# A change to a kernel

A Trainium2 kernel in raw Bass. Each change is traced through the code before it is run; then its result is given, and at the end why.

## The inputs

From the reference program:

~~~python
kernel_name = 'mk_flamingo_gated_d2_seqx_r4_698d0b'
~~~

The reference program's inputs, by name, type and shape:

~~~text
x: float32 [32, 112, 256]
ctx_768: float32 [32, 375, 192]
g_xattn: float32 [2]
g_ffn: float32 [2]
L0_xattn_Wq: float32 [256, 256]
L0_xattn_Wk: float32 [256, 192]
L0_xattn_Wv: float32 [256, 192]
L0_xattn_Wo: float32 [256, 256]
L0_xattn_bo: float32 [256]
L0_ffn_W: float32 [256, 256]
L0_ffn_b: float32 [256]
L0_ffn_lora_down: float32 [4, 100]
L0_ffn_lora_up: float32 [50, 4]
L0_ffn_down_aux: float32 [100, 256]
L0_ffn_up_aux: float32 [256, 50]
L1_xattn_Wq: float32 [256, 256]
L1_xattn_bq: float32 [256]
L1_xattn_Wk: float32 [192, 256]
L1_xattn_bk: float32 [256]
L1_xattn_Wv: float32 [192, 256]
L1_xattn_bv: float32 [256]
L1_ffn_W_qkv: float32 [256, 768]
L1_ffn_b_qkv: float32 [768]
L1_ffn_W_gate: float32 [256, 8]
L1_ffn_b_gate: float32 [8]
L1_ffn_W_experts: float32 [8, 256, 256]
L1_ffn_b_experts: float32 [8, 256]
~~~

## The kernel

This version passes the check below. Parts that the changes do not touch are left out, as marked.

~~~python
import math
from contextlib import ExitStack
import concourse.bass as bass
from concourse import mybir
F32 = mybir.dt.float32
F16 = mybir.dt.float16
U32 = mybir.dt.uint32
ALU = mybir.AluOpType
ACT = mybir.ActivationFunctionType
AX = mybir.AxisListType
P = 128
SX = 16.0
SW = 256.0
SM = 1024.0
# ... lines 15 to 25 left out
    def __init__(self, sem, steps, by=1):
        self.sem, self.steps, self.by = sem, steps.split(), by
    def after(self, step, b):
        return b * (self.by * len(self.steps)) + self.by * (self.steps.index(step) + 1)
def first(b):
    return isinstance(b, int) and b == 0
def past(b):
    return not (isinstance(b, int) and b < 0)
def flamingo_kernel(nc, x, ctx_T, ctx_n, consts, consts16, k_init, gates, b_lin, w_lin, lora_downT, down_aux, lora_upT, up_auxT,
                    w_l1v, w_l1qT, w_l1kT, last_l1q, w_qk, w_vg, w_exp, last_rows, rows_init, sums_init, tab_init, pads, out):
    NB, LQ, D = x.shape
    _, LKP, NKC, DN = ctx_n.shape
    LK = LKP * NKC
# ... lines 39 to 50 left out
    NW = D + 2
    with ExitStack() as ctx:
        def sb(name, shape, dt=F32):
            return ctx.enter_context(nc.sbuf_tensor(name, shape, dt))
# ... lines 55 to 58 left out
        def sem(name):
            return ctx.enter_context(nc.semaphore(name))
        quad = ctx.enter_context(nc.psum_tensor("quad", [P, 4, 512], F32))
        bankD, bankC, bankB, bankE = (ctx.enter_context(nc.psum_tensor(f"bank{n}", [P, 512], F32)) for n in "DCBE")
        cst = sb("cst", list(consts.shape))
        ident = cst[:, 0:P]
# ... lines 65 to 71 left out
        sel2 = c16[:, LQ:5 * LQ].rearrange("p (i k) -> p i k", i=4)
        sel0 = c16[:, 5 * LQ:5 * LQ + 2 * LKP].rearrange("p (j k) -> p j k", j=2)
        c0 = 5 * LQ + 2 * LKP
# ... lines 75 to 94 left out
        last = sb("last", [P, NR])
# ... lines 96 to 107 left out
        kc0 = sb("kc0", [P, 2, LK], F16)
        kcA, kcB, kcm = (sb(n, [P, LK], F16) for n in ("kcA", "kcB", "kcm"))
        ctn = sb("ctn", [LKP, NKC, DN])
        k_hi, k_lo = pair("k", [P, KD, LK])
        v0_hi, v0_lo = pair("v0", [LKP, NKC, H0, HD0 + 1])
# ... lines 113 to 121 left out
        q_hi, q_lo = pair("q", [P, KD, LQ])
        mx0, m0h = sb("mx0", [LQ, P]), sb("m0h", [P, LQ], F16)
        p0T = sb("p0T", [LKP, 2, NKC, 2, LQ])
        p0_hi, p0_lo = pair("p0", [LKP, 2, NKC, 2, P])
        rec0, o0 = sb("rec0", [LQ, H0]), sb("o0", [LQ, D])
        oT_hi, oT_lo = pair("oT", [P, KD, LQ])
        qp_hi, qp_lo = pair("qp", [P, KD, LQ])
        mx1, m1h = sb("mx1", [LQ, 1]), sb("m1h", [P, LQ], F16)
        p1T = sb("p1T", [LKP, NKC, LQ])
        z = sb("z", [P, KD, LQ])
        rr1 = sb("rr1", [LQ, 1])
        q2_hi, q2_lo = pair("q2", [P, KD, 2, LQ])
# ... lines 134 to 139 left out
        mx2, m2h = sb("mx2", [LQ, P]), sb("m2h", [P, LQ], F16)
# ... lines 141 to 147 left out
        rows = sb("rows", [LQ, 2, NW])
        row_hi = rows[:, 0, 0:D // 2].bitcast(F16)
        row_lo = rows[:, 0, D // 2:D].bitcast(F16)
        row_c, row_id = rows[:, :, D], rows[:, :, D + 1].bitcast(U32)
        x3b = sb("x3b", [LQ, D])
        tab = sb("tab", [1, 2, 2, E])
        key, best, hot, prod = sb("key", [1, 2, E]), sb("best", [1, 2]), sb("hot", [1, 2, E]), sb("prod", [1, 2, 2, E])
        picked = sb("picked", [1, 4 * PICKS], U32)
        total, totf = sb("total", [1, E], U32), sb("totf", [1, E])
        SETS = 1 + RING
        tin = [sb(f"tin{n}", [LQ, 2, NW]) for n in range(SETS)]
# ... lines 159 to 164 stand in the diff
        gates_s = chain("gates_s", "tanh scaled")
        gated_s = chain("gated_s", "wo b_o wf wv wvg")
        blin_s = chain("blin_s", "scaled half packed")
        lora_s = chain("lora_s", "ps1 t1 ps2 t2 less_last ps added")
        l1q_s = chain("l1q_s", "less_last")
        A_s = chain("A_s", "ps hi lo")
        wk_s, wv_s, wqo_s = (chain(n + "_s", "hi lo") for n in ("wk", "wv0", "wqo"))
        wf_s, wqk_s, wvg_s = (chain(n + "_s", "less_last hi lo") for n in ("wf", "wqk", "wvg"))
        wex_s = [chain(f"wex{j}_s", "less_last hi lo") for j in range(NG)]
# ... lines 174 to 178 left out
        ctT = [chain(f"ctT{n}", "hi lo") for n in range(2)]
        kps = chain("kps", "ps hi lo")
        vps = chain("vps", "ps hi lo")
        ln = [chain(f"ln{n}", "stats mean_var var_eps rstd shift xn") for n in range(4)]
        xTs = [chain(f"xT{n}s", "ps hi lo") for n in range(4)]
        qs = chain("qs", "ps hi lo")
        sh0 = [chain(f"sh0_{g}", "ps max") for g in range(2)]
        mt0 = chain("mt0", "ps copy")
        st0 = [chain(f"st0_{g}", "ps exp hi lo") for g in range(2)]
        pv0 = chain("pv0", "ps recip norm")
        ot_s = chain("ot_s", "ps hi lo")
        wo_s = chain("wo_s", "ps x1")
        f0_s = chain("f0_s", "ps x2")
        qps = chain("qps", "ps first hi lo")
        sh1 = chain("sh1", "ps max")
        mt1 = chain("mt1", "ps copy")
        st1 = chain("st1", "ps exp")
        zs = chain("zs", "ps copy")
        o1_s = chain("o1_s", "ps recip x3")
        qk_s = chain("qk_s", "ps qhi khi qlo klo")
        vg_s = chain("vg_s", "ps v lo max negmax exp")
# ... lines 200 to 204 left out
        row_s = chain("row_s", "hi lo")
# ... lines 206 to 209 left out
        total_s, padded = chain("total_s", "copy whole"), sem("padded")
        tin_in = [chain(f"tin{n}_in", "k0 k1", DMA) for n in range(SETS)]
        tT_s = [chain(f"tT{n}_s", "ps copy") for n in range(SETS)]
# ... lines 213 to 217 left out
        mt2 = chain("mt2", "ps copy")
        st2 = [chain(f"st2_{g}", ("ps exp hi lo", "exp hi lo")[g]) for g in range(2)]
# ... lines 220 to 254 left out
        def _(sp):
            def load_ctx_T(b):
                if past(b - 1):
                    sp.wait_ge(ctT[0].sem, ctT[0].after("lo", b - 1))
                    sp.wait_ge(ctT[1].sem, ctT[1].after("lo", b - 1))
# ... lines 260 to 262 left out
                    sp.wait_ge(zs.sem, zs.after("ps", c - 1))
# ... lines 264 to 272 left out
            def fetch_held(b):
# ... lines 274 to 276 left out
                if past(b - 1):
                    sp.wait_ge(st1.sem, st1.after("ps", b - 1))
                sp.dma_start(kc0[:], hold[b, :, 0:2, :]).then_inc(fetched.sem, DMA)
                sp.dma_start(kcA[0:64, :], hold[b, 0:64, 2, :]).then_inc(fetched.sem, DMA)
                sp.dma_start(kcA[64:P - 1, :], hold[b, 65:P, 2, :]).then_inc(fetched.sem, DMA)
                sp.dma_start(kcB[0:64, :], hold[b, 0:64, 2, :]).then_inc(fetched.sem, DMA)
                sp.dma_start(kcm[32:33, :], hold[b, 64:65, 2, :]).then_inc(fetched.sem, DMA)
            def hold_context(a):
                sp.wait_ge(ctT[0].sem, ctT[0].after("lo", a))
                sp.wait_ge(ctT[1].sem, ctT[1].after("lo", a))
# ... lines 287 to 290 left out
            def twin_rows(d):
                if dense(d):
                    return
                sp.wait_ge(row_s.sem, row_s.after("lo", d))
                sp.dma_start(rows[:, 1, 0:D], rows[:, 0, 0:D]).then_inc(twin_s.sem, DMA)
# ... lines 296 to 313 left out
            def pad_regions(d):
                if not isinstance(d, int) or d != NS - 1:
                    return
                sp.wait_ge(total_s.sem, total_s.after("copy", 0))
# ... lines 318 to 329 left out
            sp.dma_start(rows[:], rows_init).then_inc(tables_in, DMA)
# ... lines 331 to 333 left out
            for n, t in enumerate((kcA, kcB, kcm)):
# ... lines 335 to 347 left out
            def body(a, b, c, d, e, f, t, more):
                A, B, C, DD, EE, FF = (v is not None for v in (a, b, c, d, e, f))
                for tile in t[0:1]: load_tile(*tile)
                if B: load_x0(b)
                if C: fetch_held(c)
                if C: load_ctx_n(c)
# ... lines 354 to 357 left out
                if EE: pad_regions(e)
# ... lines 359 to 372 left out
        def _(pe):
            mm = pe.matmul
            def group(o, terms):
                for n, (w, m) in enumerate(terms):
                    last = mm(o, w, m, start=(n == 0), stop=(n == len(terms) - 1))
                return last
            def three(wh, wl, mh, ml):
                return [(wh, mh), (wh, ml), (wl, mh)]
            def lora_1(b):
                if first(b):
                    pe.wait_ge(lora_in, 4 * DMA)
                    mm(bankE[0:RANK, 0:D], ldT[:], dax[:], start=True, stop=True).then_inc(lora_s.sem, 1)
            def lora_2(b):
                if first(b):
                    pe.wait_ge(lora_s.sem, lora_s.after("t1", 0))
                    mm(bankE[0:UDIM, 0:D], luT[:], t1[:], start=True, stop=True).then_inc(lora_s.sem, 1)
            def lora_3(b):
                if first(b):
                    pe.wait_ge(lora_s.sem, lora_s.after("less_last", 0))
                    for c in range(KD):
                        end = mm(bankD[:, c * D:(c + 1) * D], t2d[:, c * P:(c + 1) * P], uaT[:], start=True, stop=True)
                    end.then_inc(lora_s.sem, 1)
            def layer1_A(a):
                if first(a):
                    pe.wait_ge(layer1_in, 4 * DMA)
                    pe.wait_ge(l1q_s.sem, l1q_s.after("less_last", 0))
                    for m in range(KD):
                        last = group(bankC[:, m * DN:(m + 1) * DN], [(l1q[:, c, m * P:(m + 1) * P], l1k[:, c, :]) for c in range(KD)])
                    last.then_inc(A_s.sem, 1)
            def kv_terms(w, cols, keys, stationary_w):
                wh, wl = lin_hi[:, w, :, cols], lin_lo[:, w, :, cols]
                xh, xl, xs = kvA[:, 0, keys], kvA[:, 1, keys], kvA[:, 2, keys]
                terms = [(wh[:, 0], xh), (wh[:, 0], xl), (wl[:, 0], xh), (wh[:, 1], xs), (wl[:, 1], xs)]
                return terms if stationary_w else [(m, w) for w, m in terms]
            def project_k(a):
                if first(a):
                    pe.wait_ge(filled, FILLED)
                    pe.wait_ge(wk_s.sem, wk_s.after("lo", 0))
                pe.wait_ge(ctT[0].sem, ctT[0].after("lo", a))
                pe.wait_ge(ctT[1].sem, ctT[1].after("lo", a))
                if past(a - 1):
                    pe.wait_ge(st0[0].sem, st0[0].after("exp", a - 1))
                for m in range(KD):
                    last = group(quad[:, m, 0:LK], kv_terms(WK, slice(m * P, (m + 1) * P), slice(0, LK), True))
                last.then_inc(kps.sem, 1)
            def project_v(a):
                if first(a):
                    pe.wait_ge(wv_s.sem, wv_s.after("lo", 0))
                if past(a - 1):
                    pe.wait_ge(st0[1].sem, st0[1].after("exp", a - 1))
                for c in range(NKC):
                    last = group(quad[0:LKP, 2 + c // 2, c % 2 * D:(c % 2 + 1) * D],
                                 kv_terms(WV, slice(0, D), slice(c * LKP, (c + 1) * LKP), False))
                last.then_inc(vps.sem, 1)
            def norm_T(n, b, bank, free, step, fb):
# ... lines 428 to 430 left out
                    pe.wait_ge(A_s.sem, A_s.after("lo", 0))
# ... lines 432 to 436 left out
                for c in range(KD):
                    last = pe.transpose(bank[:, c * LQ:(c + 1) * LQ], xn[n][:, c * P:(c + 1) * P], ident[0:LQ, 0:LQ])
                last.then_inc(xTs[n].sem, 1)
            def project_q(b):
                if first(b):
                    pe.wait_ge(wqo_s.sem, wqo_s.after("lo", 0))
                pe.wait_ge(xTs[0].sem, xTs[0].after("lo", b))
                h, l = xT[0]
                for m in range(KD):
                    cols = slice(m * P, (m + 1) * P)
                    last = group(bankB[:, m * LQ:(m + 1) * LQ], [t for c in range(KD) for t in three(
                        lin_hi[:, WQ, c, cols], lin_lo[:, WQ, c, cols], h[:, c, :], l[:, c, :])])
                last.then_inc(qs.sem, 1)
# ... lines 450 to 459 stand in the diff
                        last.then_inc(sh0[h // 2].sem, 1)
            def max0_T(b):
                pe.wait_ge(sh0[0].sem, sh0[0].after("max", b))
                pe.wait_ge(sh0[1].sem, sh0[1].after("max", b))
# ... lines 464 to 480 stand in the diff
                pe.wait_ge(st0[1].sem, st0[1].after("lo", b))
                for h in range(H0):
                    last = group(bankB[:, h * (HD0 + 1):(h + 1) * (HD0 + 1)], [t for c in range(NKC) for t in three(
                        p0_hi[:, h % 2, c, h // 2, :], p0_lo[:, h % 2, c, h // 2, :], v0_hi[:, c, h, :], v0_lo[:, c, h, :])])
                last.then_inc(pv0.sem, 1)
            def out0_T(b):
                pe.wait_ge(pv0.sem, pv0.after("norm", b))
                for c in range(KD):
                    last = pe.transpose(bankB[:, c * LQ:(c + 1) * LQ], o0[:, c * P:(c + 1) * P], ident[0:LQ, 0:LQ])
                last.then_inc(ot_s.sem, 1)
            def project_o(b):
                if first(b):
                    pe.wait_ge(blin_s.sem, blin_s.after("packed", 0))
                pe.wait_ge(ot_s.sem, ot_s.after("lo", b))
                group(bankB[0:LQ, 0:D], [t for c in range(KD) for t in three(
                    oT_hi[:, c, :], oT_lo[:, c, :], lin_hi[:, WO, c, :], lin_lo[:, WO, c, :])] + [(ones16, b_o[:])]).then_inc(wo_s.sem, 1)
            def ffn0(c_):
                if first(c_):
                    pe.wait_ge(wf_s.sem, wf_s.after("lo", 0))
                pe.wait_ge(xTs[1].sem, xTs[1].after("lo", c_))
                h, l = xT[1]
                group(bankC[0:LQ, 0:D], [t for c in range(KD) for t in three(
                    h[:, c, :], l[:, c, :], lin_hi[:, WF, c, :], lin_lo[:, WF, c, :])]).then_inc(f0_s.sem, 1)
            def query_keys(c_):
                if first(c_):
                    pe.wait_ge(A_s.sem, A_s.after("lo", 0))
                pe.wait_ge(xTs[2].sem, xTs[2].after("lo", c_))
                h, l = xT[2]
                for m in range(KD):
                    cols = slice(m * P, (m + 1) * P)
                    last = group(bankC[:, m * LQ:(m + 1) * LQ], [t for c in range(KD) for t in three(
                        A_hi[:, c, cols], A_lo[:, c, cols], h[:, c, :], l[:, c, :])])
                last.then_inc(qps.sem, 1)
            def scores1(c_):
                pe.wait_ge(qps.sem, qps.after("lo", c_))
                pe.wait_ge(fetched.sem, fetched.after("m", c_))
# ... lines 517 to 530 stand in the diff
                pe.wait_ge(cn_in.sem, cn_in.after("c", c_))
                for m in range(KD):
                    last = group(bankC[:, m * LQ:(m + 1) * LQ],
                                 [(ctn[:, c, m * P:(m + 1) * P], p1T[:, c, :]) for c in range(NKC)])
                last.then_inc(zs.sem, 1)
            def out1(c_):
                if first(c_):
                    pe.wait_ge(gated_s.sem, gated_s.after("wv", 0))
                pe.wait_ge(zs.sem, zs.after("copy", c_))
                group(bankC[0:LQ, 0:D + 1], [(z[:, c, :], wv1[:, c, :]) for c in range(KD)]).then_inc(o1_s.sem, 1)
            def project_qk(d):
                if first(d):
                    pe.wait_ge(wqk_s.sem, wqk_s.after("lo", 0))
                pe.wait_ge(xTs[3].sem, xTs[3].after("lo", d))
                h, l = xT[3]
                for m in range(4):
                    cols = slice(m * P, (m + 1) * P)
                    last = group(bankD[:, m * LQ:(m + 1) * LQ], [t for c in range(KD) for t in three(
                        wqk_hi[:, c, cols], wqk_lo[:, c, cols], h[:, c, :], l[:, c, :])])
                last.then_inc(qk_s.sem, 1)
            def project_vg(d):
                if first(d):
                    pe.wait_ge(wvg_s.sem, wvg_s.after("lo", 0))
                pe.wait_ge(xTs[3].sem, xTs[3].after("lo", d))
# ... lines 555 to 564 left out
                group(bankE[0:LQ, 0:NVG], [t for c in range(KD) for t in three(
                    h[:, c, :], l[:, c, :], wvg_hi[:, c, :], wvg_lo[:, c, :])]).then_inc(vg_s.sem, 1)
            def scores2(d, a, b):
                pe.wait_ge(qk_s.sem, qk_s.after("khi", d))
                if a is not None:
                    pe.wait_ge(kps.sem, kps.after("lo", a))
                    pe.wait_ge(vps.sem, vps.after("lo", a))
                elif b is not None:
                    pe.wait_ge(st0[0].sem, st0[0].after("exp", b))
                    pe.wait_ge(st0[1].sem, st0[1].after("exp", b))
                else:
                    pe.wait_ge(st2[1].sem, st2[1].after("exp", d - 1))
                for i in range(4):
                    for n in range(4):
                        r = slice(32 * n, 32 * n + 32)
                        last = mm(quad[0:LQ, n, i * LQ:(i + 1) * LQ], q2_hi[r, i // 2, i % 2, :], k2_hi[r, i // 2, :],
                                  start=True, stop=True)
                last.then_inc(sh2.sem, 1)
            def max2_T(d):
                pe.wait_ge(sh2.sem, sh2.after("max_b", d))
# ... lines 585 to 602 stand in the diff
                    return
                if first(d):
                    pe.wait_ge(tables_in, 4 * DMA)
                pe.wait_ge(gate_s.sem, gate_s.after("eq", d))
                if past(d - 1):
                    pe.wait_ge(sums_s.sem, sums_s.after("second", d - 1))
                group(ranks, [(from_here, eq[:, 0, :]), (from_here, eq[:, 1, :]), (one16, sums[:])]).then_inc(rank_s.sem, 1)
            after_dense = {LOOPED - 1: NS, LOOPED + 1: NS + 1, LOOPED + 3: NS + 2, LOOPED + 6: NS + 3}
# ... lines 611 to 635 left out
            def tile_y(n, u, s):
                if first(s):
                    for j in range(NG):
                        pe.wait_ge(wex_s[j].sem, wex_s[j].after("lo", 0))
                pe.wait_ge(tT_s[n].sem, tT_s[n].after("copy", u))
                for k, e in enumerate(chosen[n]):
                    last = group(tile_bank(s)[0:LQ, k * D:(k + 1) * D],
# ... lines 643 to 645 left out
            def experts(j, d):
                if not dense(d):
                    return
                if j == 0:
                    pe.wait_ge(vg_s.sem, vg_s.after("exp", d))
# ... lines 651 to 653 left out
                cols = slice(2 * j, 2 * j + 2)
                group(bankE[0:LQ, 0:2 * D], [t for c in range(KD) for t in three(
                    h[:, c, :], l[:, c, :], wex_hi[:, c, cols].rearrange("p e n -> p (e n)"),
                    wex_lo[:, c, cols].rearrange("p e n -> p (e n)"))]).then_inc(moe[j].sem, 1)
            def values2(d):
                pe.wait_ge(st2[0].sem, st2[0].after("lo", d))
                pe.wait_ge(st2[1].sem, st2[1].after("lo", d))
                pe.wait_ge(vg_s.sem, vg_s.after("lo", d))
                pe.wait_ge(mt2.sem, mt2.after("copy", d))
                for h in range(H1):
                    c, n, s = h // 8, h % 8 // 2, h % 2
                    last = group(bankD[:, h * (HD1 + 1):(h + 1) * (HD1 + 1)], three(
                        p2_hi[:, n, 2 * c + s, :], p2_lo[:, n, 2 * c + s, :], v2_hi[:, h, :], v2_lo[:, h, :]))
                last.then_inc(pv2.sem, 1)
            def body(a, b, c, d, e, f, t):
                A, B, C, DD, EE, FF = (v is not None for v in (a, b, c, d, e, f))
                if DD: sums1(d)
                if EE: experts(1, e)
                for tile in t[0:1]: tile_experts(*tile)
                if B: norm_T(0, b, bankB, wo_s, "x1", b - 1)
                if DD: out1(d)
                if EE: max2_T(e)
# ... lines 676 to 681 stand in the diff
                for tile in t[0:1]: tile_T(*tile)
                if B: scores0(b)
                if C: ffn0(c)
                if B: lora_3(b)
                for tile in t[0:1]: tile_y(*tile)
# ... lines 687 to 694 stand in the diff
                if DD: norm_T(3, d, bankD, pv2, "norm", d - 1)
                if C: norm_T(2, c, bankC, f0_s, "x2", c)
                if A: project_v(a)
                if C: query_keys(c)
                for tile in t[2:3]: tile_experts(*tile)
                if DD: project_vg(d)
                if B: values0(b)
                if C: scores1(c)
                for tile in t[2:3]: tile_T(*tile)
                if DD: project_qk(d)
                if C: max1_T(c)
                if B: out0_T(b)
                if A: lora_1(a)
                if B: layer1_A(b)
# ... lines 709 to 714 stand in the diff
            iterations(pe, body)
        @block.scalar
        def _(act):
            act.wait_ge(gates_in, DMA)
            act.activation(th[:], gate_in[:], ACT.Tanh).then_inc(gates_s.sem, 1)
            act.wait_ge(gates_s.sem, gates_s.after("tanh", 0))
            act.activation(ths[:], th[:, 3:4], ACT.Copy, scale=1 / (SX * SW)).then_inc(gates_s.sem, 1)
            act.wait_ge(filled, FILLED)
# ... lines 723 to 745 left out
            def A_hi_copy(a):
                if first(a):
                    act.wait_ge(A_s.sem, A_s.after("ps", 0))
                    act.activation(A_hi[:], bankC[:].rearrange("p (k n) -> p k n", k=KD), ACT.Copy, scale=SW).then_inc(A_s.sem, 1)
# ... lines 750 to 756 left out
            def hi(ch, step, b, dst, src, scale, free, fstep, fb):
                act.wait_ge(ch.sem, ch.after(step, b))
                if past(fb):
                    act.wait_ge(free.sem, free.after(fstep, fb))
                act.activation(dst, src, ACT.Copy, scale=scale).then_inc(ch.sem, 1)
            def cols(bank, k, w, rows=P):
                return bank[0:rows, 0:k * w].rearrange("p (k w) -> p k w", k=k)
# ... lines 764 to 766 left out
                    act.wait_ge(ctT[1].sem, ctT[1].after("lo", a - 1))
                act.activation(kvs[64:P, :], ctf[64:P, 1, :], ACT.Copy, scale=SX).then_inc(ctT[1].sem, 1)
            def keys_hi(a):
                hi(kps, "ps", a, k_hi[:], quad[:, 0:2, 0:LK], 1 / SW, st0[1], "ps", a - 1)
            def values_copy(a):
                hi(vps, "ps", a, v0_hi[:].rearrange("p c h e -> p (c h) e")[:, :, 0:HD0],
                   quad[0:LKP, 2:4, :].rearrange("p n (w e) -> p (n w) e", e=HD0)[:, 0:NKC * H0, :], 1 / SW, pv0, "ps",
                   a - 1)
            def max0_copy(b):
                hi(mt0, "ps", b, m0h[:], bankB[:, 0:LQ], 1 / SM, st0[1], "ps", b - 1)
            def exp0(g, b):
                act.wait_ge(st0[g].sem, st0[g].after("ps", b))
                if past(b - 1):
                    act.wait_ge(st0[g].sem, st0[g].after("lo", b - 1))
                cs = (slice(0, 2), slice(2, 3))[g]
                act.activation(p0T[:, :, cs].rearrange("p r c j q -> p r (c j q)"), quad[0:LKP, 2 * g:2 * g + 2, 0:(4, 2)[g] * LQ],
                               ACT.Exp, scale=HD0 ** -0.5 / SX ** 2).then_inc(st0[g].sem, 1)
            def probs0_hi(g, b):
                act.wait_ge(st0[g].sem, st0[g].after("exp", b))
                if past(b - 1):
                    act.wait_ge(pv0.sem, pv0.after("ps", b - 1))
                cs = (slice(0, 2), slice(2, 3))[g]
                act.activation(p0_hi[:, :, cs, :, 0:LQ].rearrange("p r c j q -> p r (c j) q"),
                               p0T[:, :, cs].rearrange("p r c j q -> p r (c j) q"), ACT.Copy).then_inc(st0[g].sem, 1)
            def out0_hi(b):
                hi(ot_s, "ps", b, oT_hi[:], cols(bankB, KD, LQ), SX, wo_s, "ps", b - 1)
            def qp_first(c):
                act.wait_ge(qps.sem, qps.after("ps", c))
                if past(c - 1):
# ... lines 796 to 802 stand in the diff
                    act.wait_ge(zs.sem, zs.after("ps", c - 1))
                act.activation(p1T[:], cols(bankC, NKC, LQ, LKP), ACT.Exp, scale=SX ** -2).then_inc(st1.sem, 1)
            def sums1_copy(c):
                hi(zs, "ps", c, z[:], cols(bankC, KD, LQ), 1.0, o1_s, "ps", c - 1)
            def qk_hi(d):
                act.wait_ge(qk_s.sem, qk_s.after("ps", d))
                if past(d - 1):
                    act.wait_ge(st2[0].sem, st2[0].after("ps", d - 1))
                for s in range(2):
                    last = act.activation(q2_hi[:, :, s, :], cols(bankD, KD, LQ), ACT.Identity, scale=parity[:, s:s + 1])
# ... lines 813 to 816 left out
                act.wait_ge(vg_s.sem, vg_s.after("ps", d))
                if past(d - 1):
                    act.wait_ge(pv2.sem, pv2.after("ps", d - 1))
# ... lines 820 to 828 left out
            def max2_copy(d):
                hi(mt2, "ps", d, m2h[:], bankD[:, 0:LQ], 1 / SM, st2[0], "ps", d - 1)
            def exp2(g, d):
                act.wait_ge(st2[0].sem, st2[0].after("ps", d))
                if past(d - 1):
                    act.wait_ge(st2[g].sem, st2[g].after("lo", d - 1))
                act.activation(p2T[:, 2 * g:2 * g + 2].rearrange("p n i q -> p n (i q)"),
                               quad[0:LQ, 2 * g:2 * g + 2, 0:4 * LQ], ACT.Exp, scale=HD1 ** -0.5 / SX ** 2)\
                    .then_inc(st2[g].sem, 1)
            def probs2_hi(g, d):
                act.wait_ge(st2[g].sem, st2[g].after("exp", d))
                if past(d - 1):
                    act.wait_ge(pv2.sem, pv2.after("ps", d - 1))
                act.activation(p2_hi[:, 2 * g:2 * g + 2, :, 0:LQ], p2T[:, 2 * g:2 * g + 2], ACT.Copy).then_inc(st2[g].sem, 1)
            def tile_copy(n, u, s):
                act.wait_ge(tT_s[n].sem, tT_s[n].after("ps", u))
                if past(u - 1):
                    act.wait_ge(ty_s[n].sem, ty_s[n].after("ps", u - 1))
# ... lines 847 to 849 left out
                act.wait_ge(ty_s[n].sem, ty_s[n].after("ps", u))
# ... lines 851 to 859 left out
                act.wait_ge(moe[j].sem, moe[j].after("ps", d))
# ... lines 861 to 875 left out
                    act.wait_ge(xTs[n].sem, xTs[n].after("ps", b - 1))
                    if n == 3 and not dense(b - 1):
                        act.wait_ge(row_s.sem, row_s.after("lo", b - 1))
                w = D if n == 0 else D - 1
                act.activation(xn[n][:, 0:w], src[:, 0:w], ACT.Identity, bias=ln_sh[n][:], scale=ln_rs[n][:]).then_inc(ln[n].sem, 1)
            def xT_hi(n, b, bank, free, fstep, fb=None):
                hi(xTs[n], "ps", b, xT[n][0][:], cols(bank, KD, LQ), 1.0 if n == 3 else SX, free, fstep, b - 1 if fb is None else fb)
            def body(a, b, c, d, e, f, t):
                A, B, C, DD, EE, FF = (v is not None for v in (a, b, c, d, e, f))
# ... lines 885 to 887 left out
                if EE: weigh_experts(1, e)
                if C: A_hi_copy(c)
                if B: xT_hi(0, b, bankB, qs, "ps")
                if EE: max2_copy(e)
                if C: wex_hi_copy(3, c)
                if A: wk_hi(a)
                if EE: weigh_experts(2, e)
                if C: normalise(1, x1, c)
                if EE: exp2(0, e)
                if EE: weigh_experts(3, e)
                if B: hi(qs, "ps", b, q_hi[:], cols(bankB, KD, LQ), 1 / SW, st0[1], "ps", b - 1)
                if EE: exp2(1, e)
                if C: xT_hi(1, c, bankC, f0_s, "ps")
                for tile in t[0:1]: tile_copy(*tile)
                if B: lora_t2(b)
                if EE: probs2_hi(1, e)
                if DD: wqk_hi_copy(d)
                if EE: probs2_hi(0, e)
# ... lines 906 to 915 left out
                if C: normalise(2, x2, c)
                if B: probs0_hi(1, b)
                if C: xT_hi(2, c, bankC, qps, "ps")
# ... lines 919 to 921 left out
                if C: wex_hi_copy(1, c)
                if DD: wex_hi_copy(0, d)
                for tile in t[1:2]: tile_out(*tile)
                if C: qp_first(c)
                if C: hi(qps, "first", c, qp_hi[:], cols(bankC, KD, LQ), 1 / SW, st1, "ps", c - 1)
# ... lines 927 to 930 left out
                if C: max1_copy(c)
# ... lines 932 to 934 left out
                if C: exp1(c)
# ... lines 936 to 939 left out
        def _(dve):
            ts, stt, tt = dve.tensor_scalar, dve.scalar_tensor_tensor, dve.tensor_tensor
            def weights_lo(ch, dst, src, dst_hi):
                dve.wait_ge(ch.sem, ch.after("hi", 0))
# ... lines 944 to 955 left out
                    dve.wait_ge(lora_s.sem, lora_s.after("ps", 0))
# ... lines 957 to 961 left out
            def A_lower(a):
                if first(a):
                    weights_lo(A_s, A_lo[:], bankC[:].rearrange("p (k n) -> p k n", k=KD), A_hi[:])
# ... lines 965 to 981 left out
            def cols(bank, k, w, rows=P):
                return bank[0:rows, 0:k * w].rearrange("p (k w) -> p k w", k=k)
            def lo(ch, b, dst, src, scale, dst_hi, free, fstep, fb):
                dve.wait_ge(ch.sem, ch.after("hi", b))
# ... lines 986 to 997 left out
            def ctxT_lo(n, a):
# ... lines 999 to 1001 left out
                lo(ctT[n], a, kvA[:, 1 + n, :], ctf[:, n, :], SX, (kvA[:, 0, :], kvs[:])[n], vps, "ps", a - 1)
            def keys_lo(a):
                lo(kps, a, k_lo[:], quad[:, 0:2, 0:LK], 1 / SW, k_hi[:], st0[1], "ps", a - 1)
            def max0(g, b):
                dve.wait_ge(sh0[g].sem, sh0[g].after("ps", b))
                if past(b - 1):
                    dve.wait_ge(mt0.sem, mt0.after("ps", b - 1))
                dve.tensor_reduce(mx0[:].rearrange("p (r j) -> p r j", r=2)[:, :, g], quad[0:LQ, 2 * g:2 * g + 2, 0:LK],
                                  AX.X, ALU.max).then_inc(sh0[g].sem, 1)
            def values_lo(a):
                lo(vps, a, v0_lo[:].rearrange("p c h e -> p (c h) e")[:, :, 0:HD0],
                   quad[0:LKP, 2:4, :].rearrange("p n (w e) -> p (n w) e", e=HD0)[:, 0:NKC * H0, :], 1 / SW,
                   v0_hi[:].rearrange("p c h e -> p (c h) e")[:, :, 0:HD0], pv0, "ps", a - 1)
            def probs0_lo(g, b):
                dve.wait_ge(st0[g].sem, st0[g].after("hi", b))
                if past(b - 1):
                    dve.wait_ge(pv0.sem, pv0.after("ps", b - 1))
                cs = (slice(0, 2), slice(2, 3))[g]
# ... lines 1020 to 1024 left out
                dve.wait_ge(pv0.sem, pv0.after("ps", b))
# ... lines 1026 to 1030 left out
                    dve.wait_ge(ot_s.sem, ot_s.after("ps", b - 1))
# ... lines 1032 to 1048 left out
            def max1(c):
                dve.wait_ge(sh1.sem, sh1.after("ps", c))
                if past(c - 1):
                    dve.wait_ge(mt1.sem, mt1.after("ps", c - 1))
                dve.tensor_reduce(mx1[:], bankC[0:LQ, 0:LK], AX.X, ALU.max).then_inc(sh1.sem, 1)
            def recip1(c):
                dve.wait_ge(o1_s.sem, o1_s.after("ps", c))
                dve.reciprocal(rr1[:], bankC[0:LQ, D:D + 1]).then_inc(o1_s.sem, 1)
            def q2_lower(d):
                dve.wait_ge(qk_s.sem, qk_s.after("khi", d))
                if past(d - 1):
                    dve.wait_ge(st2[0].sem, st2[0].after("ps", d - 1))
                for s in range(2):
                    last = stt(q2_lo[:, :, s, :], cols(bankD, KD, LQ), parity[:, s:s + 1], q2_hi[:, :, s, :], ALU.mult,
                               ALU.subtract)
                last.then_inc(qk_s.sem, 1)
            def k2_lower(d):
                dve.wait_ge(qk_s.sem, qk_s.after("khi", d))
                if past(d - 1):
                    dve.wait_ge(st2[0].sem, st2[0].after("ps", d - 1))
# ... lines 1069 to 1073 left out
                    dve.wait_ge(pv2.sem, pv2.after("ps", d - 1))
                stt(v2_lo[:, :, 0:HD1], bankE[0:LQ, 0:D].rearrange("p (h e) -> p h e", h=H1), 1 / SW, v2_hi[:, :, 0:HD1],
                    ALU.mult, ALU.subtract).then_inc(vg_s.sem, 1)
            def probs2_lo(g, d):
                dve.wait_ge(st2[g].sem, st2[g].after("hi", d))
                if past(d - 1):
                    dve.wait_ge(pv2.sem, pv2.after("ps", d - 1))
                tt(p2_lo[:, 2 * g:2 * g + 2, :, 0:LQ].rearrange("p n i q -> p (n i) q"),
                   p2T[:, 2 * g:2 * g + 2].rearrange("p n i q -> p (n i) q"),
                   p2_hi[:, 2 * g:2 * g + 2, :, 0:LQ].rearrange("p n i q -> p (n i) q"), ALU.subtract).then_inc(st2[g].sem, 1)
            def gate_logit_max(d):
                dve.wait_ge(vg_s.sem, vg_s.after("lo", d))
# ... lines 1086 to 1088 left out
            def gate_neg(d):
                dve.wait_ge(vg_s.sem, vg_s.after("max", d))
                if past(d - 1):
                    dve.wait_ge(vg_s.sem, vg_s.after("exp", d - 1))
                ts(ng[:], mg[:], -1 / (SX * SW), None, ALU.mult).then_inc(vg_s.sem, 1)
            def gate_max(d):
                dve.wait_ge(vg_s.sem, vg_s.after("exp", d))
# ... lines 1096 to 1112 left out
            def gate_recip(d):
                dve.wait_ge(vg_s.sem, vg_s.after("exp", d))
# ... lines 1115 to 1122 left out
                dve.wait_ge(rank_s.sem, rank_s.after("ps", d))
# ... lines 1124 to 1174 left out
            def max2(g, d):
                dve.wait_ge(sh2.sem, sh2.after("ps", d))
                if past(d - 1):
                    dve.wait_ge(mt2.sem, mt2.after("ps", d - 1))
                dve.tensor_reduce(mx2[:].rearrange("p (n w) -> p n w", n=4)[:, 2 * g:2 * g + 2, 0:4],
                                  quad[0:LQ, 2 * g:2 * g + 2, 0:4 * LQ].rearrange("p n (i k) -> p n i k", i=4),
# ... lines 1181 to 1183 left out
                dve.wait_ge(pv2.sem, pv2.after("ps", d))
# ... lines 1185 to 1195 left out
            def body(a, b, c, d, e, f, t):
                A, B, C, DD, EE, FF = (v is not None for v in (a, b, c, d, e, f))
                if FF: wqk_lo_half(f)
                if DD: probs0_lo(0, d)
                if EE: xT_lo(2, e, bankC, qps, "ps")
                if FF: xT_lo(3, f, bankD, *read_xT3(f - 1))
                if C: mean_var(0, c)
                if DD: probs0_lo(1, d)
                if C: keys_lo(c)
                if EE: lo(qps, e, qp_lo[:], cols(bankC, KD, LQ), 1 / SW, qp_hi[:], st1, "ps", e - 1)
# ... lines 1206 to 1210 left out
                if EE: max1(e)
# ... lines 1212 to 1216 left out
                if C: values_lo(c)
# ... lines 1218 to 1220 left out
                if EE: wex_lo_half(1, e)
# ... lines 1222 to 1233 left out
                if C: xT_lo(0, c, bankB, qs, "ps")
# ... lines 1235 to 1237 left out
                if EE: recip1(e)
                if FF: looped(f, pick_take)
                if FF: pick_rest(f)
                if EE: residual(o1_s, "x3", e, x3, bankC, x2, None, None, 3)
                if EE: stats(3, x3, o1_s, "x3", e)
                if FF: wex_lo_half(2, f)
                if C: bias_o(c)
                if C: lo(qs, c, q_lo[:], cols(bankB, KD, LQ), 1 / SW, q_hi[:], st0[1], "ps", c - 1)
                if EE: mean_var(3, e)
                if DD: xT_lo(1, d, bankC, f0_s, "ps")
                if C: max0(0, c)
                if C: max0(1, c)
                if DD: residual(f0_s, "x2", d, x2, bankC, x1, o1_s, "x3", 2)
# ... lines 1251 to 1253 left out
                if C: lora_add(c)
# ... lines 1255 to 1266 left out
        def _(pool):
# ... lines 1268 to 1273 left out
            pool.memset(m1h[:], 0.0).then_inc(filled, 1)
# ... lines 1275 to 1330 left out
            def less_wex(j, b):
                if first(b):
                    pool.wait_ge(experts_in, 2 * DMA)
                    es = slice(2 * j, 2 * j + 2)
# ... lines 1335 to 1350 left out
                pool.wait_ge(rank_s.sem, rank_s.after("ps", d))
# ... lines 1352 to 1370 left out
            def split_rows(d):
# ... lines 1372 to 1378 left out
                pool.wait_ge(row_s.sem, row_s.after("hi", d))
                pool.tensor_tensor(row_lo, xn[3][:], row_hi, ALU.subtract).then_inc(row_s.sem, 1)
            def spread_rows(d):
# ... lines 1382 to 1389 left out
                for k in range(2):
                    pool.indirect_dma_start(sorted_rows, bass.IndirectOffsetOnAxis(pos[:, k:k + 1], 0), rows[:, k, :], None)\
# ... lines 1392 to 1435 left out
            def ctxT_hi(a):
                pool.wait_ge(ct_in.sem, ct_in.after("c", a))
                if past(a - 1):
                    pool.wait_ge(held.sem, held.after("c", a - 1))
                    pool.wait_ge(vps.sem, vps.after("ps", a - 1))
                pool.nop(nofuse=True)
                pool.tensor_scalar(kvA[:, 0, :], ctf[:, 0, :], SX, 0.0, ALU.mult, ALU.add).then_inc(ctT[0].sem, 1)
            def add_experts(j, b):
# ... lines 1444 to 1450 left out
                for n, step in enumerate(("even", "odd")):
# ... lines 1452 to 1465 left out
            def body(a, b, c, d, e, f, t):
                A, B, C, DD, EE, FF = (v is not None for v in (a, b, c, d, e, f))
                if EE: add_experts(1, e)
# ... lines 1469 to 1472 left out
                if C: less_wex(1, c)
                if B: gate_wf(b)
                if C: rstd(2, c)
                if B: less_l1q(b)
                if C: less_wvg(c)
# ... lines 1478 to 1482 left out
                if EE: add_experts(2, e)
# ... lines 1484 to 1487 left out
                if C: less_wqk(c)
# ... lines 1489 to 1491 left out
                if C: less_wex(2, c)
                if DD: gate_weights(d)
                if EE: add_experts(3, e)
                if DD: next_ids(d)
                for tile in t[1:2]: add_tile(1, *tile)
                if EE: finish(e)
# ... lines 1498 to 1509 left out
def kernel(x, ctx_768, g_xattn, g_ffn, L0_xattn_Wq, L0_xattn_Wk, L0_xattn_Wv, L0_xattn_Wo, L0_xattn_bo, L0_ffn_W,
# ... lines 1511 to 1517 left out
    B, LQ, D = x.shape
    LK, DK = ctx_768.shape[1:]
    T = 128
    def rows(w):
        return w.reshape(-1, T, w.shape[1]).transpose(1, 0, 2)
    def dup(w):
        return rows(np.concatenate([w[:DK], w[T:DK]], axis=0))
# ... lines 1525 to 1539 left out
    LKP = LK // 3
    ones16 = np.zeros((T, LQ), np.float16)
    ones16[0:2] = 16.0
    sel2 = np.zeros((T, 4, LQ), np.float16)
    sel0 = np.zeros((T, 2, LKP), np.float16)
    for i in range(4):
        sel2[i::32, i] = -1024.0
    sel2[4::32] = -1024.0
    for j in range(2):
        sel0[j::64, j] = -1024.0
    sel0[2::64] = -1024.0
# ... lines 1551 to 1554 left out
    consts16 = np.concatenate([ones16, sel2.reshape(T, -1), sel0.reshape(T, -1), route16.reshape(T, -1)], axis=1)
# ... lines 1556 to 1571 left out
    last_l1q = a["l1q"][D - 1].copy()
# ... lines 1573 to 1585 left out
    arrays = {
# ... lines 1587 to 1590 left out
        "w_lin": f(np.stack([dup(a["wk"].T), dup(a["wv"].T), rows(a["wq"].T), rows(a["wo"].T), rows(a["wf"].T)], axis=1)),
        "lora_downT": f(np.asarray(L0_ffn_lora_down).T), "down_aux": f(L0_ffn_down_aux),
        "lora_upT": f(np.asarray(L0_ffn_lora_up).T), "up_auxT": f(np.asarray(L0_ffn_up_aux).T),
        "w_l1v": f(rows(l1v)),
        "w_l1qT": f(rows(a["l1q"].T)),
        "w_l1kT": f(rows(l1kT)),
        "last_l1q": f(last_l1q.reshape(2, T).T[:, :, None]),
        "w_qk": f(rows(a["wqkv"][:, :2 * D])),
        "w_vg": f(rows(np.concatenate([a["wqkv"][:, 2 * D:], a["wg"]], axis=1))),
# ... lines 1600 to 1610 left out
~~~

## The check

Each version is built for the chip and then run in the instruction-level simulator with its race detector on. The run must end, and the outputs must be finite and agree with the reference within bounds. A version can fail by a data race, a semaphore race, a deadlock, NaN or inf, wrong values, a read of memory that it has not written, or a refusal by the build. The simulator fills memory that was never written with NaN and refuses most reads of bytes that still belong to an earlier tile. The race detector takes semaphore waits and drains, with what follows from them, as order. Queue order serves between TensorE's matmuls and transposes, except in the row-tile case below; on another engine it does not order a compute instruction's write after an earlier compute instruction's read, whatever the distance. It also counts as data races, when nothing orders them, two engines on one PSUM bank and 32-partition quadrant, reads included; two matmuls from different row tiles of one tiling mode into one bank and quadrant; and two Pool instructions in which different Q7 cores both read or both write the same 16 partitions, the cores being counted from each operand's start partition. A wait on an engine's compute instruction covers its earlier compute instructions. Most reads of SBUF or PSUM bytes last written under another tensor's name are refused, padding included.

## Change 1, to the kernel above

~~~diff
--- before.py
+++ after.py
@@ -159,6 +159,7 @@
         tT = [sb(f"tT{n}", [P, 2, 2 * KD, LQ], F16) for n in range(SETS)]
         ty = [sb(f"ty{n}", [LQ, 2, D]) for n in range(SETS)]
         ranks = bankE[0:LQ, 0:E]
+        max1_row = bankC[0:1, 384:384 + LQ]
         gates_in, consts_in, keys_in, wk_in, wv_in, linear_in, wf_in, lora_in, layer1_in, ffn1_in, experts_in = (sem(n + "_in") for n in (
             "gates", "consts", "keys", "wk", "wv", "linear", "wf", "lora", "layer1", "ffn1", "experts"))
         filled = sem("filled")
@@ -450,10 +451,11 @@
             def scores0(b):
                 pe.wait_ge(qs.sem, qs.after("hi", b))
                 pe.wait_ge(kps.sem, kps.after("lo", b))
-                pe.wait_ge(vps.sem, vps.after("lo", b))
-                if past(b - 3):
-                    pe.wait_ge(st2[1].sem, st2[1].after("exp", b - 3))
                 for h in range(H0):
+                    if h == 2:
+                        pe.wait_ge(vps.sem, vps.after("lo", b))
+                    if h % 2 == 0 and past(b - 3):
+                        pe.wait_ge(st2[h // 2].sem, st2[h // 2].after("exp", b - 3))
                     r, c = slice(h % 2 * HD0, h % 2 * HD0 + HD0), h // 2
                     last = mm(quad[0:LQ, h, 0:LK], q_hi[r, c, :], k_hi[r, c, :], start=True, stop=True)
                     if h % 2:
@@ -464,17 +466,25 @@
                 pe.wait_ge(qs.sem, qs.after("lo", b))
                 pe.transpose(bankB[:, 0:LQ], mx0[:], ident[0:LQ, 0:LQ]).then_inc(mt0.sem, 1)
             def scores0_T(g, b):
-                pe.wait_ge(mt0.sem, mt0.after("copy", b))
                 for c in ((0, 1), (2,))[g]:
                     keys = slice(c * LKP, (c + 1) * LKP)
                     for j in range(2):
-                        for n in range(4):
+                        for n in range(3):
                             for r in range(2):
                                 rows = slice(64 * r, 64 * r + 64)
-                                w = (k_hi[rows, j, keys], k_lo[rows, j, keys], k_hi[rows, j, keys], sel0[rows, j, :])[n]
-                                m = (q_hi[rows, j, :], q_hi[rows, j, :], q_lo[rows, j, :], m0h[rows, :])[n]
+                                w = (k_hi[rows, j, keys], k_lo[rows, j, keys], k_hi[rows, j, keys])[n]
+                                m = (q_hi[rows, j, :], q_hi[rows, j, :], q_lo[rows, j, :])[n]
                                 o = (c % 2 * 2 + j) * LQ
-                                last = mm(quad[0:LKP, 2 * g + r, o:o + LQ], w, m, start=(n == 0), stop=(n == 3))
+                                mm(quad[0:LKP, 2 * g + r, o:o + LQ], w, m, start=(c % 2 + j + n == 0), stop=False)
+            def shift0_T(g, b):
+                pe.wait_ge(mt0.sem, mt0.after("copy", b))
+                for c in ((0, 1), (2,))[g]:
+                    for j in range(2):
+                        for r in range(2):
+                            rows = slice(64 * r, 64 * r + 64)
+                            o = (c % 2 * 2 + j) * LQ
+                            last = mm(quad[0:LKP, 2 * g + r, o:o + LQ], sel0[rows, j, :], m0h[rows, :], start=False,
+                                      stop=(c == 1 + g and j == 1))
                 last.then_inc(st0[g].sem, 1)
             def values0(b):
                 pe.wait_ge(st0[0].sem, st0[0].after("lo", b))
@@ -517,14 +527,18 @@
                 group(bankC[0:LQ, 0:LK], [(qp_hi[:, 0, :], kc0[:, 0, :]), (qp_hi[:, 1, :], kcA[:])]).then_inc(sh1.sem, 1)
             def max1_T(c_):
                 pe.wait_ge(sh1.sem, sh1.after("max", c_))
-                pe.transpose(bankC[0:1, 0:LQ], mx1[:], ident[0:LQ, 0:LQ]).then_inc(mt1.sem, 1)
+                pe.transpose(max1_row, mx1[:], ident[0:LQ, 0:LQ]).then_inc(mt1.sem, 1)
             def scores1_T(c_):
+                for c in range(NKC):
+                    keys = slice(c * LKP, (c + 1) * LKP)
+                    for n, (w, m) in enumerate([
+                            (kc0[:, 0, keys], qp_hi[:, 0, :]), (kc0[:, 0, keys], qp_lo[:, 0, :]), (kc0[:, 1, keys], qp_hi[:, 0, :]),
+                            (kcA[:, keys], qp_hi[:, 1, :]), (kcB[:, keys], qp_lo[:, 1, :])]):
+                        mm(bankC[0:LKP, c * LQ:(c + 1) * LQ], w, m, start=(c + n == 0), stop=False)
+            def shift1_T(c_):
                 pe.wait_ge(mt1.sem, mt1.after("copy", c_))
                 for c in range(NKC):
-                    keys = slice(c * LKP, (c + 1) * LKP)
-                    last = group(bankC[0:LKP, c * LQ:(c + 1) * LQ], [
-                        (kc0[:, 0, keys], qp_hi[:, 0, :]), (kc0[:, 0, keys], qp_lo[:, 0, :]), (kc0[:, 1, keys], qp_hi[:, 0, :]),
-                        (kcA[:, keys], qp_hi[:, 1, :]), (kcB[:, keys], qp_lo[:, 1, :]), (kcm[:, keys], m1h[:])])
+                    last = mm(bankC[0:LKP, c * LQ:(c + 1) * LQ], kcm[:, c * LKP:(c + 1) * LKP], m1h[:], start=False, stop=(c == NKC - 1))
                 last.then_inc(st1.sem, 1)
             def sums1(c_):
                 pe.wait_ge(st1.sem, st1.after("exp", c_))
@@ -585,18 +599,18 @@
                 pe.wait_ge(qk_s.sem, qk_s.after("klo", d))
                 pe.transpose(bankD[:, 0:LQ], mx2[:], ident[0:LQ, 0:LQ]).then_inc(mt2.sem, 1)
             def scores2_T(d):
-                pe.wait_ge(mt2.sem, mt2.after("copy", d))
                 for c in range(KD):
                     for t in range(3):
                         for n in range(4):
                             r = slice(32 * n, 32 * n + 32)
                             mm(quad[0:LQ, n, c * 2 * LQ:(c + 1) * 2 * LQ], (k2_hi, k2_hi, k2_lo)[t][r, c, :],
-                               (q2_hi, q2_lo, q2_hi)[t][r, c].rearrange("p s q -> p (s q)"), start=(t == 0), stop=False)
-                    for i in (2 * c, 2 * c + 1):
-                        for n in range(4):
-                            r = slice(32 * n, 32 * n + 32)
-                            last = mm(quad[0:LQ, n, i * LQ:(i + 1) * LQ], sel2[r, i, :], m2h[r, :], start=False,
-                                      stop=(i % 2 == 1))
+                               (q2_hi, q2_lo, q2_hi)[t][r, c].rearrange("p s q -> p (s q)"), start=(c + t == 0), stop=False)
+            def shift2_T(d):
+                pe.wait_ge(mt2.sem, mt2.after("copy", d))
+                for i in range(4):
+                    for n in range(4):
+                        r = slice(32 * n, 32 * n + 32)
+                        last = mm(quad[0:LQ, n, i * LQ:(i + 1) * LQ], sel2[r, i, :], m2h[r, :], start=False, stop=(i == 3))
                 last.then_inc(st2[0].sem, 1)
             def rank(d):
                 if dense(d):
@@ -676,6 +690,7 @@
                 if EE: experts(2, e)
                 if B: lora_2(b)
                 if EE: scores2_T(e)
+                if EE: shift2_T(e)
                 if EE: experts(3, e)
                 if B: project_q(b)
                 if C: norm_T(1, c, bankC, o1_s, "x3", c - 1)
@@ -687,8 +702,10 @@
                 if B: max0_T(b)
                 for tile in t[1:2]: tile_experts(*tile)
                 if B: scores0_T(0, b)
+                if B: scores0_T(1, b)
+                if B: shift0_T(0, b)
                 for tile in t[1:2]: tile_T(*tile)
-                if B: scores0_T(1, b)
+                if B: shift0_T(1, b)
                 if EE: values2(e)
                 if A: project_k(a)
                 for tile in t[1:2]: tile_y(*tile)
@@ -709,6 +726,7 @@
                 if DD: experts(0, d)
                 if DD: rank(d)
                 if C: scores1_T(c)
+                if C: shift1_T(c)
                 for tile in t[2:3]: tile_y(*tile)
                 if DD: scores2(d, a, b)
                 if B: project_o(b)
@@ -796,7 +814,7 @@
                     act.wait_ge(st1.sem, st1.after("ps", c - 1))
                 act.activation(m1h[32:33, :], bankC[0:1, LQ:2 * LQ], ACT.Copy, scale=1 / SW).then_inc(qps.sem, 1)
             def max1_copy(c):
-                hi(mt1, "ps", c, m1h[0:1, :], bankC[0:1, 0:LQ], 1 / SM, st1, "ps", c - 1)
+                hi(mt1, "ps", c, m1h[0:1, :], max1_row, 1 / SM, st1, "ps", c - 1)
             def exp1(c):
                 act.wait_ge(st1.sem, st1.after("ps", c))
                 if past(c - 1):
~~~

### Trace

1. Hunks in order.
   - `max1_row = bankC[0:1, 384:384 + LQ]`: a new name for PSUM bankC, partition 0, columns from 384.
   - `scores0`: the `vps` "lo" wait moves to h == 2. The `st2[1]` wait for b-3 becomes `st2[h // 2]` at h 0 and 2. Touches quad banks 0..3.
   - `scores0_T`: loses the `mt0` "copy" wait and its fourth term, and starts once per bank. New `shift0_T` holds the wait, the `sel0`/`m0h` term and the `st0[g]` increment.
   - `max1_T` writes `max1_row`. `scores1_T` loses the `mt1` "copy" wait, with one start for bankC. New `shift1_T` waits, adds `kcm`/`m1h` and increments `st1`.
   - `scores2_T`/`shift2_T`: the same split on quad, with `mt2`, `m2h` and `st2[0]`.
   - PE body: both `scores0_T` calls precede `shift0_T(0)`; `shift1_T` and `shift2_T` directly follow their scores.
   - ACT `max1_copy` reads `max1_row`.

2. Is `max1_row` in bounds and legal? bankC is `[P, 512]` fp32. `quad[0:LQ, n, i * LQ:(i + 1) * LQ]` with i up to 3 in a 512-column bank requires LQ ≤ 128, so 384 + LQ ≤ 512. The scores occupy columns 0 to 3·LQ ≤ 384, so the bytes are disjoint. PE writes PSUM and ACT reads it at a 4-byte start. The row is written by the transpose before `mt1` "ps". Legal.

3. Do the early `scores0` matmuls meet a reader of quad? h = 0 and 1 write banks 0 and 1. `project_k` wrote `quad[:, m, 0:LK]` for m = 0, 1, and its readers are `keys_hi` and `keys_lo`, ended by the `kps` "lo" wait. `exp2(0, ...)` reads `quad[0:LQ, 0:2]` and ends with `st2[0]` "exp", waited at h = 0 for b-3. h = 2 and 3 write banks 2 and 3, which `values_copy` and `values_lo` read; the `vps` "lo" wait stands before h = 2, along with `st2[1]` "exp". At b = 0, 1, 2 the `past(b - 3)` guard skips waits for groups that do not exist. Each pair of banks is guarded by its own readers.

4. Does one start per bank give the right sums in `scores0_T`? For g = 0, `c % 2 + j + n == 0` is true only at c=0, j=0, n=0, once for r=0 in bank 0 and once for r=1 in bank 1. That clears the bits of the whole bank over LKP's quadrants. The region at o = LQ (c=0, j=1, n=0) then finds clear bits and overwrites; n = 1, 2 add. At c=1, o = 2·LQ and 3·LQ do likewise. For g = 1, c = 2 gives c % 2 = 0, so the start falls at j=0, n=0 in banks 2 and 3. The Trainium skill's page on PSUM describes this idiom: a start on the first matmul of the bank, with later groups on disjoint columns. `shift0_T` adds with start=False onto set bits, using the same o. Row tile r always has its own bank 2g+r, so two row tiles never share a bank. The values hold.

5. Does `scores0_T` without the `mt0` wait overwrite something in use? The DVE `max0` reads quad. `max0_T`, earlier on PE, waits for `sh0[0]` and `sh0[1]` "max", so both readers are finished. It also waits for `qs` "lo", which covers `q_lo`; `k_lo` is covered by `kps` "lo". ACT is meanwhile reading bankB in `max0_copy`, a different bank. With `scores0_T(1, b)` now before `shift0_T(0, b)`, `exp0(0, b)` reads banks 0 and 1, while anything still running for g = 1 is in banks 2 and 3. `m0h` is read only after the "copy" wait in `shift0_T(0)`, and the `mt0` wait still precedes `tile_T` and `values0`. Each `st0[g]` still gets one "ps" increment per trip, on the last matmul.

6. `scores2_T`: `start=(c + t == 0)` fires at c=0, t=0 once in each bank n. At c=1, t=0, columns 2·LQ to 4·LQ find clear bits and overwrite. The shifts for i = 0..3 add. Row tile n uses bank n alone. `max2_T` waited for `sh2` "max_b" and `qk_s` "klo", the last step of its chain, so quad's reader and the q2/k2 halves are done. `max2_copy` reads bankD, while `scores2_T` writes quad. This split is clean.

7. Values of `scores1_T`: start at c=0, n=0 clears bankC's bits over the LKP quadrants but leaves the data, so the row at column 384 survives. c = 1 and 2 overwrite and then add. `shift1_T` adds the last term and increments `st1` once. The arithmetic is sound.

8. Is bankC free of another engine when `scores1_T` begins? `max1_T(c)` transposes into `max1_row` and raises `mt1` "ps". ACT then runs `hi(mt1, "ps", c, m1h[0:1, :], max1_row, ...)`, a read of bankC, partition 0, quadrant 0. `scores1_T(c)` writes `bankC[0:LKP, c * LQ:(c + 1) * LQ]`, also bankC and quadrant 0. The old version opened with `pe.wait_ge(mt1.sem, mt1.after("copy", c_))`; that wait now stands in `shift1_T`, after all 15 matmuls. Different columns do not help: the Trainium skill's PSUM page states that a TensorE write and a ScalarE read of one bank and quadrant collide even at disjoint columns, and the check counts them as a race.

9. Does something between `max1_T(c)` and `scores1_T(c)` on PE stand in for the wait? The calls are `out0_T(b)`, `lora_1(a)`, `layer1_A(b)`, `experts(0, d)` and `rank(d)`.
   - `experts(0, d)` waits for `vg_s` "exp" and `rank(d)` for `gate_s` "eq". The "exp" step may follow `max1_copy(c)` on ACT, which would give order in trips that have d. ACT's gate lines are left out.
   - Both are under `if DD`. If d trails c, as the stage guards indicate, the first trip with c = 0 has no d and neither wait occurs.
   - `lora_1` and `layer1_A` act only for the first index, and their waits concern loads and weights.
   - `out0_T(b)` waits for `pv0` "norm". That result needs `pv0` "ps" from `values0(b)`, which PE issued before `max1_T(c)`. The chain as printed names no `mt1` "copy". An indirect order, such as through an earlier DVE instruction waiting on a later ACT one, could help. Some of those DVE and ACT lines are left out, so this is not certain.
   No printed line orders the ACT read before the PE write.

10. Correction to the scope of step 9: the race concerns only the copy. `max1` on DVE also reads bankC, but `max1_T` waits for `sh1` "max". `qp_first` and the `qps` copies are finished before `scores1`, through `qps` "lo". `exp1` waits for `st1` "ps" from `shift1_T`, after every PE write. `m1h` is overwritten only after `st1` "ps" of c-1, and that increment follows the last reader.

11. Weighing. The accumulation flags, the quad splits and the semaphore counts all hold. The remaining fault is the bankC pair: `max1_copy` reads `max1_row` while the unguarded `scores1_T` writes the same bank and quadrant. Separate columns protect the bytes but not the bank. The forecast is a data race of the PSUM bank kind; the chance of passing is that an unprinted ACT/DVE order happens to cover it.

Verdict before the run: it fails with a data race (chance of passing: 12 in 100).

### Result

The version failed with a data race.

~~~text
PsumBankConflict: PSUM bank conflict (core 0): PE WRITE(bankC) and the earlier Activation READ(bankC) both use PSUM bank 5, partitions 0-31, and nothing orders them: the earlier instruction is Activation instruction #44 and engine PE is only synchronized with Activation instructions through #42.
Prior Instruction I-7273 : ACT Activation wait:S[mt1]>=1 out=[dt.float16@m1h_set:[[112, 1], [1, 112]]] in=[dt.float32@bankC_set+384:[[512, 1], [1, 112]], 0, 0.0009765625, 0] func=ActivationFunctionType.Copy  update:S[mt1]++1
Current Instruction I-1453 :  PE Matmult out=[dt.float32@bankC_set:[[512, 125], [1, 112]]] in=[dt.float16@qp_hi_set:[[224, 128], [1, 112]], dt.float16@kc0_set:[[750, 128], [1, 125]]] start_tensor_calc=True stop_tensor_calc=False tile_size=(128, 128) tile_position=(0, 0) 
~~~

## Trying a fix

Step 8 found this fault: ACT #44 is `max1_copy` reading `bankC_set+384`, and I-1453 is the first matmul of `scores1_T`. PE is ordered only through ACT #42. The `mt1` "copy" wait must precede every bankC score write. The quad splits read other banks.

~~~diff
--- before.py
+++ after.py
@@ -530,4 +530,5 @@
                 pe.transpose(max1_row, mx1[:], ident[0:LQ, 0:LQ]).then_inc(mt1.sem, 1)
             def scores1_T(c_):
+                pe.wait_ge(mt1.sem, mt1.after("copy", c_))
                 for c in range(NKC):
                     keys = slice(c * LKP, (c + 1) * LKP)
@@ -537,5 +538,4 @@
                         mm(bankC[0:LKP, c * LQ:(c + 1) * LQ], w, m, start=(c + n == 0), stop=False)
             def shift1_T(c_):
-                pe.wait_ge(mt1.sem, mt1.after("copy", c_))
                 for c in range(NKC):
                     last = mm(bankC[0:LKP, c * LQ:(c + 1) * LQ], kcm[:, c * LKP:(c + 1) * LKP], m1h[:], start=False, stop=(c == NKC - 1))
~~~

The moved wait puts `max1_copy` before the first bankC write of `scores1_T`; `shift1_T` follows in the same PE queue, so it still sees the copied `m1h` row. No count changes, and the old kernel waited at this same place, so no new deadlock is expected. The remaining risk is a hidden second fault in the `scores0` waits or the single starts per bank; steps 3, 4, 6 and 7 support those. Chance of passing: 88 in 100.

The patched version passed the check.

The run confirms that the restored order cures the race; no copy of the patched version ran on a chip. It gives up the overlap of the `scores1_T` matmuls with `max1_copy`; the shift split and `max1_row` stay. The try's "must precede every bankC score write" is too wide: `scores1` writes bankC scores before the maximum exists. The "quad splits" write quad; their copies read bankB and bankD.

## Why change 1 failed

The deciding rule goes by PSUM bank and 32-partition quadrant, not by column; the check states it, and so does the Trainium skill's PSUM page. Before the change, the wait at the head of `scores1_T` protected the pair. A chip is exposed too: that page measures such overlaps raising `PSUM_COLLISION`, with readers mostly getting wrong data. Whether these two instructions overlap in time there was not tried.

The trace in hindsight. Step 8 decided it, and its count of 15 matmuls holds: 3 key chunks by 5 terms. With LQ = 112 the row of step 2 ends at column 495, inside 512.

Step 9 rested partly on left-out ACT and DVE lines and on the guess "If d trails c". The message closes that doubt for c = 0, the trip in which the copy waits for `mt1` >= 1. Whether later trips that have d were ordered through `vg_s` or `gate_s` stays open.

Steps 3 to 7 are borne out in the simulator: the patched version keeps the `scores0`, `scores0_T` and `scores2_T` splits, and also the single start and the separate shift for bankC. The trace named no second fault, and the run showed none.

To carry over. When a wait is moved past matmuls so that they can start early, check every other engine's access that the wait ordered, read or write, by PSUM bank and quadrant; moving it to free columns of the same bank and quadrant does not replace the order.
